# A change to a kernel

A Trainium2 kernel in raw Bass. Each change is traced through the code before it is run; then its result is given, and at the end why.

## The inputs

The reference program's inputs, by name, type and shape:

~~~text
x: float32 [625, 512]
src: int32 [20000]
dst: int32 [20000]
edge_type_8: int32 [20000]
L0_gnn_W_self: float32 [512, 512]
L0_gnn_b_self: float32 [512]
L0_gnn_W_rel: float32 [16, 512, 512]
L0_gnn_b_rel: float32 [16, 512]
L0_ffn_router_w: float32 [8, 512]
L0_ffn_router_b: float32 [8]
L0_ffn_fc1_w: float32 [8, 2048, 512]
L0_ffn_fc1_b: float32 [8, 2048]
L0_ffn_fc2_w: float32 [8, 512, 1024]
L0_ffn_fc2_b: float32 [8, 512]
~~~

## The kernel

This version passes the check below. Parts that the changes do not touch are left out, as marked.

~~~python
from contextlib import ExitStack
import concourse.bass as bass
from concourse import mybir
F32 = mybir.dt.float32
F16 = mybir.dt.float16
I32 = mybir.dt.int32
U32 = mybir.dt.uint32
ACT = mybir.ActivationFunctionType
ALU = mybir.AluOpType
AX_X = mybir.AxisListType.X
P = 128
NODES = 625
D = 512
KD = D // P
NT = (NODES + P - 1) // P
PADDED = NT * P
LAST = NODES - (NT - 1) * P
EDGES = 20000
RELS = 8
EXPERTS = 8
HID = 1024
KH = HID // P
EP = 125
EC = EDGES // EP
EDGE_CHUNKS = (EDGES + NT * (P - 1)) // P
COLS_PER_REL = EC // RELS
COLS_PER_TILE = COLS_PER_REL // NT
RING = 20
HALF = RING // 2
SEG = 2 * COLS_PER_REL
TAIL = EDGE_CHUNKS - 4 * SEG
assert TAIL == 1 and SEG == 2 * RING
CH = 1024
REL_CHUNKS = 2
GNN_CHUNKS = REL_CHUNKS * (2 * RELS + 1)
SLOTS = 12
RAW = 4
TOK = 313
SX = 64.0
SW = 64.0
SH = 64.0
SA = 16.0
LN_EPS = 1e-5
def fc1_order(j):
    return 2 * j + 1 if j < 4 else 4 + j
def build(nc, x, src, dst, rel, gnn_w, b_self, b_rel, router_w, router_b, ffn_w, fc1_b, fc2_b, out):
    with ExitStack() as ctx:
        def sb(name, shape, dt):
            return ctx.enter_context(nc.sbuf_tensor(name, shape, dt))
        def sem(name):
            return ctx.enter_context(nc.semaphore(name))
# ... lines 52 to 56 left out
        w_lo = sb("w_lo", [P, SLOTS, CH], F16)
        def self_sb(t):
            return (w_hi[:, KH + t, :] if t < 4 else w_lo[:, KH, :]).bitcast(F32)
        scratch = sb("scratch", [P, 2 * NT * 1024 + (RING + 1) * 1024 + 20 * 456 + (SEG + 1) * P], F16)
        cut = [0]
        def part(cols):
            cut[0] += cols
            return scratch[:, cut[0] - cols:cut[0]]
        rows_out = part(2 * NT * 1024).rearrange("p (q t c) -> p q t c", q=2, t=NT)
        gathered = part((RING + 1) * 1024).rearrange("p (s c) -> p s c", c=1024)
        sort_hot = part(20 * 456).rearrange("p (s c) -> p s c", c=456)
        dest_hot = part((SEG + 1) * P).rearrange("p (s c) -> p s c", c=P)
        cut[0] = 2 * NT * 1024
        def edge_part(rows, dt):
            return part(2 * rows * EC).bitcast(dt).rearrange("p (n c) -> p n c", c=EC)
        edge_in = edge_part(3, I32)
# ... lines 73 to 75 left out
        place = edge_part(2, F32)
        place_i = edge_part(2, I32)
        lo_i = edge_part(2, I32)
        rel_f = edge_part(1, F32)[:, 0, :]
# ... lines 80 to 87 left out
        glu = part(2 * 2 * 320).bitcast(F32).rearrange("p (c n) -> p c n", c=2)
        cwT = part(2 * PADDED).bitcast(F32)[0:EXPERTS, :]
        xn = sb("xn", [P, 2, D], F32)
        bias_row = sb("bias_row", [P, 2, D], F32)
        b_self_row = sb("b_self_row", [P, D], F32)
        ident = sb("ident", [P, P], F32)
        zeros = sb("zeros", [P, D], F16)
        iota_f = sb("iota_f", [P, 176], F32)
        iota_h = sb("iota_h", [P, 176], F16)
        iota_i = sb("iota_i", [P, 176], I32)
        before = sb("before", [P, P], F32)
        ones = sb("ones", [P, EC], F32)
        stats = sb("stats", [P, NT, 6], F32)
        mv = sb("mv", [P, NT, 2], F32)
        rstd = sb("rstd", [P, NT], F32)
        std = sb("std", [P, NT], F32)
        node_f = sb("node_f", [P, 2, EC], F32)
        code_f = sb("code_f", [P, 2, EC], F32)
        part_sum = sb("part_sum", [P, 2, NT], F32)
        pad_i = sb("pad_i", [P, 2, NT], I32)
        pad_f = sb("pad_f", [P, 2, NT], F32)
# ... lines 109 to 112 left out
        pos_hi = sb("pos_hi", [P, 2 * EC], F32)
        bank_f = sb("bank_f", [1, 2, EDGE_CHUNKS], F32)
        bank_i = sb("bank_i", [1, 2, EDGE_CHUNKS], I32)
        code_i = sb("code_i", [P, EDGE_CHUNKS], I32)
        part_i = sb("part_i", [P, 2, EDGE_CHUNKS], I32)
        dest_f = sb("dest_f", [P, 2, EDGE_CHUNKS], F32)
        row_f = sb("row_f", [P, EDGE_CHUNKS], F32)
        row_rel = sb("row_rel", [P, EDGE_CHUNKS], F32)
        row_idx = sb("row_idx", [P, 2, EDGE_CHUNKS], U32)
# ... lines 122 to 138 left out
        ps = ctx.enter_context(nc.psum_tensor("ps", [P, 8, 512], F32))
        ps_flat = ps[:, :, :].rearrange("p b n -> p (b n)")
        rows_dram = nc.dram_tensor("rows_dram", [2 * RELS * PADDED, 2 * D], F16, kind="Internal").ap()
        rows_by_rel = rows_dram.rearrange("(r t p) c -> p r t c", p=P, t=NT)
        s_x = sem("x_loaded")
        s_xpad = sem("x_pad_zeroed")
        s_edges = sem("edges_loaded")
        s_small = sem("small_loaded")
        s_bias = [sem(f"bias_loaded{q}") for q in range(2)]
        s_raw = [sem(f"w_raw_loaded{s}") for s in range(RAW)]
        s_const = sem("consts_ready")
        s_pool = sem("pool_chain")
        s_dve = sem("dve_chain")
# ... lines 152 to 161 left out
        s_bank = sem("bank_table_ready")
        s_hot = sem("sort_hot_ready")
        s_sorted = sem("column_sorted")
        s_dec = sem("list_decoded")
        s_tr = sem("transformed")
        s_row = sem("row_biased")
        s_rhi = sem("row_hi_ready")
        s_rlo = sem("row_lo_ready")
        s_store = [sem(f"rows_stored{q}") for q in range(2)]
# ... lines 171 to 173 left out
        s_seg = sem("chunk_summed")
# ... lines 175 to 197 left out
        def _(sp):
            for n, a in enumerate((src, dst, rel)):
                sp.dma_start(edge_in[0:EP, n, :], a.rearrange("(p c) -> p c", c=EC)).then_inc(s_edges, 16)
            sp.dma_start(x_sb[:, 0:NT - 1, :],
                         x[0:(NT - 1) * P, :].rearrange("(t p) d -> p t d", p=P)).then_inc(s_x, 16)
            sp.wait_ge(s_xpad, 1)
            sp.dma_start(x_sb[0:LAST - 1, NT - 1, :], x[(NT - 1) * P:NODES - 1, :]).then_inc(s_x, 16)
            sp.dma_start(x_sb[LAST - 1:LAST, NT - 1, :], x[NODES - 1:NODES, :]).then_inc(s_x, 16)
            def load_gnn(chunk, slot):
                sp.dma_start(w_raw[:, slot, :], gnn_w[bass.ds(chunk, 1), :, :].rearrange("a p c -> p (a c)"))\
                    .then_inc(s_raw[slot], 16)
            def load_bias(r, q):
                sp.dma_start(bias_row[:, q, :], b_rel[bass.ds(r, 1), :].to_broadcast([P, D]))\
                    .then_inc(s_bias[q], 16)
            load_gnn(0, 0)
            load_gnn(1, 1)
            load_bias(0, 0)
            sp.dma_start(b_self_row[:, :], b_self.to_broadcast([P, D])).then_inc(s_small, 16)
            sp.dma_start(rw_raw[:, :], router_w).then_inc(s_small, 16)
            sp.dma_start(rb_row[:, :], router_b.to_broadcast([P, EXPERTS])).then_inc(s_small, 16)
            sp.dma_start(b1[:, :], fc1_b).then_inc(s_small, 16)
            sp.dma_start(b2[:, :], fc2_b).then_inc(s_small, 16)
            def relation(r, q, first, last):
                sp.wait_ge(s_wlo, 2 * r + 2)
                load_gnn(2 * r + 2, 2 * (1 - q))
                load_gnn(2 * r + 3, 2 * (1 - q) + 1)
                if not last:
                    if not first:
                        sp.wait_ge(s_row, NT * r)
                    load_bias(r + 1, 1 - q)
                sp.wait_ge(s_rlo, NT * (r + 1))
                sp.dma_start(rows_by_rel[:, bass.ds(r, 1), :, :].rearrange("p r t c -> p (r t) c"),
                             rows_out[:, q, :, :]).then_inc(s_store[q], 16)
            relation(0, 0, True, False)
            relation(1, 1, False, False)
            with sp.Fori(1, RELS - 1) as i:
                relation(2 * i, 0, False, False)
                relation(2 * i + 1, 1, False, False)
            relation(2 * RELS - 2, 0, False, False)
            relation(2 * RELS - 1, 1, False, True)
            with sp.Fori(0, EXPERTS * SLOTS // RAW) as i:
                for s in range(RAW):
                    sp.wait_ge(s_wlo, GNN_CHUNKS - RAW + RAW * i + s + 1)
                    sp.dma_start(w_raw[:, s, :],
                                 ffn_w[bass.ds(RAW * i + s, 1), :, :].rearrange("a p c -> p (a c)"))\
                        .then_inc(s_raw[s], 16)
            for t in range(NT):
                sp.wait_ge(s_comb, NT * EXPERTS + t + 1)
                if t < NT - 1:
                    sp.dma_start(out[t * P:(t + 1) * P, :], acc[:, t, :]).then_inc(s_out, 16)
                else:
                    sp.dma_start(out[t * P:NODES - 1, :], acc[0:LAST - 1, t, :]).then_inc(s_out, 16)
                    sp.dma_start(out[NODES - 1:NODES, :], acc[LAST - 1:LAST, t, :]).then_inc(s_out, 16)
            sp.wait_ge(s_store[0], 16 * RELS)
            sp.wait_ge(s_store[1], 16 * RELS)
            sp.wait_ge(s_out, 16 * (NT + 1))
        @block.gpsimd
        def _(pool):
            links = [0]
            def link(ins):
                links[0] += 1
                ins.then_inc(s_pool, 1)
                pool.wait_ge(s_pool, links[0])
# ... lines 261 to 267 left out
            link(pool.tensor_copy(iota_f[:, :], iota_i[:, :]))
            pool.tensor_copy(iota_h[:, :], iota_f[:, :]).then_inc(s_const, 1)
            pool.memset(zeros[:, :], 0.0).then_inc(s_const, 1)
            pool.memset(ones[:, :], 1.0).then_inc(s_const, 1)
            def gather(l, slot):
                pool.indirect_dma_start(gathered[:, slot, :], None, rows_dram[0:(l + 1) * RELS * PADDED, :],
                                        bass.IndirectOffsetOnAxis(ap=ring_idx[:, slot:slot + 1], axis=0))\
                    .then_inc(s_gat[slot], 16)
            def gather_half(l, a, h, batch, summed):
                if summed is not None:
                    pool.wait_ge(s_seg, summed)
                    pool.sem_inc(s_idx, 1)
                at = l * EDGE_CHUNKS + RING * a + HALF * h
                pool.tensor_copy(ring_idx[:, HALF * h:HALF * h + HALF],
                                 row_idx[:, :, :].rearrange("p l c -> p (l c)")[:, bass.ds(at, HALF)])\
                    .then_inc(s_idx, 1)
                pool.wait_ge(s_idx, batch)
                pool.sem_inc(s_pool, 1)
                for s in range(HALF * h, HALF * h + HALF):
                    gather(l, s)
            turns = EDGE_CHUNKS // RING
            for l in range(2):
# ... lines 290 to 301 left out
                if l == 1:
                    pool.wait_ge(s_seg, EDGE_CHUNKS)
                pool.tensor_copy(ring_idx[:, RING:RING + 1],
                                 row_idx[:, l, EDGE_CHUNKS - 1:EDGE_CHUNKS]).then_inc(s_idx, 1)
                pool.wait_ge(s_idx, first + 4 * (turns - 1) + 1)
                gather(l, RING)
        @block.scalar
        def _(act):
            def split_hi(slot, raw, loaded):
                act.wait_ge(s_raw[raw], loaded)
                act.activation(w_hi[:, slot, :], w_raw[:, raw, :], ACT.Copy, scale=SW).then_inc(s_whi, 1)
            def layer_norm_part(n):
                act.wait_ge(s_var, n + 1)
                act.activation(std[:, :], rstd[:, :], ACT.Sqrt).then_inc(s_std, 1)
                for t in range(NT):
                    act.wait_ge(s_xT, NT * n + t + 1)
                    act.activation(xT_hi[:, :, t * P:(t + 1) * P],
                                   ps[:, 5 + t % 2, :].rearrange("p (k m) -> p k m", k=KD),
                                   ACT.Copy, scale=SX).then_inc(s_xhi, 1)
            layer_norm_part(0)
            split_hi(0, 0, 16)
            split_hi(1, 1, 16)
            act.wait_ge(s_small, 16 * 5)
            act.activation(rw_hi[:, :], rw_raw[:, :], ACT.Copy, scale=SW).then_inc(s_rwh, 1)
            def relation(r, q, i):
                for t in range(NT):
                    if t < 2:
                        slot = 2 * (1 - q) + t
                        if t == 0 and not (isinstance(r, int) and r == 0):
                            act.wait_ge(s_tr, NT * r)
                        split_hi(slot, slot, 16 * (i + 1) + 16 * q)
                    act.wait_ge(s_row, NT * r + t + 1)
                    act.activation(rows_out[:, q, t, 0:D], xn[:, t % 2, :], ACT.Copy, scale=SH)\
                        .then_inc(s_rhi, 1)
            relation(0, 0, 0)
            relation(1, 1, 0)
            with act.Fori(1, RELS) as i:
                relation(2 * i, 0, i)
                relation(2 * i + 1, 1, i)
            for t in range(NT):
                act.wait_ge(s_tr, 2 * RELS * NT + t + 1)
                act.activation(self_sb(t), ps[:, 5 + t % 2, :], ACT.Copy, scale=1.0 / (SX * SW))\
                    .then_inc(s_self, 1)
            def split_ffn(slot, n):
                raw = n[1]
                used = GNN_CHUNKS // RAW + (1 if raw < GNN_CHUNKS % RAW else 0)
                split_hi(slot, raw, 16 * (n[0] + used + 1))
            for j in range(KH):
                split_ffn(j, (j // RAW, j % RAW))
            layer_norm_part(1)
            act.wait_ge(s_dif, 1)
            act.activation(soft[:, 1, :], soft[:, 0, :], ACT.Exp).then_inc(s_exp, 1)
            def expert(e, last):
                for j in range(KH):
                    for c in range(2):
                        act.wait_ge(s_fc1, 16 * e + 2 * j + c + 1)
                        act.sem_inc(s_turn, 1)
                        act.activation(silu[:, c, 0:TOK], ps[:, 2 * c, 0:TOK], ACT.Silu,
                                       bias=b1[:, bass.ds(2 * KH * e + j, 1)], scale=1.0 / (SX * SW))\
                            .then_inc(s_silu, 1)
                        act.wait_ge(s_free1, 16 * e + 2 * j + c + 3)
                        act.activation(aT_hi[:, j, c * TOK:(c + 1) * TOK], glu[:, c, 0:TOK], ACT.Copy,
                                       scale=SA / (SX * SW)).then_inc(s_ahi, 1)
                    if j < 4:
                        n = KH + (j if last else 2 * j)
# ... lines 367 to 374 left out
        def _(dve):
            links = [0]
            def link(ins):
                links[0] += 1
                ins.then_inc(s_dve, 1)
                dve.wait_ge(s_dve, links[0])
            def split_lo(slot, raw, hi_count):
                dve.wait_ge(s_whi, hi_count)
                dve.scalar_tensor_tensor(out=w_lo[:, slot, :], in0=w_raw[:, raw, :], scalar=SW,
                                         in1=w_hi[:, slot, :], op0=ALU.mult, op1=ALU.subtract)\
                    .then_inc(s_wlo, 1)
            def layer_norm_part(n):
                for t in range(NT):
                    if n == 0:
                        if t == 0:
                            dve.wait_ge(s_x, 48)
                    ins = dve.bn_stats(stats[:, t, :], x_sb[:, t, :])
                link(ins)
                for t in range(NT):
                    ins = dve.bn_aggr(mv[:, t, :], stats[:, t, :])
                link(ins)
                dve.tensor_scalar(rstd[:, :], mv[:, :, 1], LN_EPS, None, ALU.add).then_inc(s_var, 1)
                dve.wait_ge(s_std, n + 1)
                link(dve.reciprocal(rstd[:, :], std[:, :]))
                def normalise(t):
                    if t >= 2:
                        dve.wait_ge(s_xT, NT * n + t - 1)
                    dve.tensor_scalar(xn[:, t % 2, :], x_sb[:, t, :], mv[:, t, 0:1], rstd[:, t:t + 1],
                                      ALU.subtract, ALU.mult).then_inc(s_xn, 1)
                def low(t):
                    dve.wait_ge(s_xhi, NT * n + t + 1)
                    dve.scalar_tensor_tensor(
                        out=xT_lo[:, :, t * P:(t + 1) * P],
                        in0=ps[:, 5 + t % 2, :].rearrange("p (k m) -> p k m", k=KD), scalar=SX,
                        in1=xT_hi[:, :, t * P:(t + 1) * P], op0=ALU.mult, op1=ALU.subtract)\
                        .then_inc(s_xlo, 1)
                for t in range(NT):
                    normalise(t)
                    if t >= 1:
                        low(t - 1)
                low(NT - 1)
# ... lines 416 to 419 left out
            E = slice(0, EP)
# ... lines 421 to 423 left out
            link(dve.tensor_scalar(edge_l[E, :, :], edge_in[E, 0:2, :], P - 1, None, ALU.bitwise_and))
            dve.tensor_copy(tile_f[E, :, :], edge_t[E, :, :])
            dve.tensor_copy(place[E, :, :], edge_l[E, :, :])
            dve.tensor_copy(node_f[E, 0, :], edge_in[E, 1, :])
            dve.tensor_copy(node_f[E, 1, :], edge_in[E, 0, :])
            link(dve.tensor_copy(rel_f[E, :], edge_in[E, 2, :]))
            link(dve.tensor_scalar(rel_f[E, :], rel_f[E, :], 256.0, 1.0, ALU.mult, ALU.add))
            for l in range(2):
                dve.tensor_tensor(code_f[E, l, :], place[E, l, :], rel_f[E, :], ALU.add)
            for l in range(2):
                for b in range(NT):
                    ins = dve.tensor_scalar(in_bucket[E, l, b, :], tile_f[E, l, :], float(b), None, ALU.is_equal)
# ... lines 436 to 440 left out
            link(ins)
            dve.tensor_copy(part_sum[E, :, :], running[E, :, :, EC - 1]).then_inc(s_sum, 1)
            dve.wait_ge(s_pre, 1)
            early = ps[:, 7, 0:2 * NT].rearrange("p (l b) -> p l b", l=2)
# ... lines 445 to 474 left out
                    link(dve.scalar_tensor_tensor(out=bank_f[:, l, :], in0=iota_f[0:1, 0:EDGE_CHUNKS],
                                                  scalar=pad_f[0:1, l, b:b + 1], in1=bank_f[:, l, :],
                                                  op0=ALU.is_ge, op1=ALU.add))
            dve.tensor_scalar(bank_i[:, :, :], bank_f[:, :, :], 512.0, None, ALU.mult).then_inc(s_bank, 1)
            def sort_hots(r, t, first):
                if not first:
                    dve.wait_ge(s_sorted, COLS_PER_REL * r + COLS_PER_TILE * (t + 1) - COLS_PER_REL)
                for u in range(COLS_PER_TILE):
                    s = COLS_PER_TILE * t + u
                    col = bass.ds(COLS_PER_REL * r + s, 1)
                    dve.tensor_scalar(sort_hot[E, s, 0:P], iota_h[E, 0:P], pos_lo[E, col], None, ALU.is_equal)
                    for v, value in enumerate((node_f, code_f)):
                        at = P + v * EDGE_CHUNKS
                        ins = dve.tensor_scalar(sort_hot[E, s, at:at + EDGE_CHUNKS], iota_h[E, 0:EDGE_CHUNKS],
                                                pos_hi[E, col],
                                                value[E, :, :].rearrange("p l c -> p (l c)")[:, col],
                                                ALU.is_equal, ALU.mult)
                    ins.then_inc(s_hot, 1)
            def dest_hots(l, j, slots):
                for n, s in enumerate(slots):
                    dve.tensor_scalar(dest_hot[:, s, :], iota_h[:, 0:P], dest_f[:, l, bass.ds(j + n, 1)], None,
                                      ALU.is_equal).then_inc(s_dhot, 1)
            def relation(r, q, first, second, i=None):
                for t in range(NT):
                    if t < 2:
                        slot = 2 * (1 - q) + t
                        split_lo(slot, slot, 2 * r + 3 + t)
                    dve.wait_ge(s_tr, NT * r + t + 1)
                    if t == 0:
                        dve.wait_ge(s_bias[q], 16 * (1 if i is None else i + 1))
                    if not (first and t < 2):
                        dve.wait_ge(s_rlo, NT * r + t - 1)
                    dve.scalar_tensor_tensor(out=xn[:, t % 2, :], in0=ps[:, 5 + t % 2, :],
                                             scalar=1.0 / (SX * SW), in1=bias_row[:, q, :],
                                             op0=ALU.mult, op1=ALU.add).then_inc(s_row, 1)
                    sort_hots(r, t, first)
                    if second is not None:
                        s0 = COLS_PER_REL * q + COLS_PER_TILE * t
                        if second > 0:
                            dve.wait_ge(s_seg, COLS_PER_REL * r + (COLS_PER_TILE * (t + 1) - RELS * COLS_PER_REL - SEG))
                        dest_hots(0, COLS_PER_REL * r + (COLS_PER_TILE * t - RELS * COLS_PER_REL),
                                  range(s0, s0 + COLS_PER_TILE))
                    dve.wait_ge(s_rhi, NT * r + t + 1)
                    if t == 0 and i is not None and not (isinstance(i, int) and i == 0):
                        dve.wait_ge(s_store[q], 16 * i)
                    dve.scalar_tensor_tensor(out=rows_out[:, q, t, D:2 * D], in0=xn[:, t % 2, :], scalar=SH,
                                             in1=rows_out[:, q, t, 0:D], op0=ALU.mult, op1=ALU.subtract)\
                        .then_inc(s_rlo, 1)
            def decode(l):
                dve.wait_ge(s_sorted, EC * (l + 1))
                node = ps[:, 7, 0:EDGE_CHUNKS]
                code = ps[:, 7, EDGE_CHUNKS:2 * EDGE_CHUNKS]
                link(dve.tensor_copy(code_i[:, :], code))
                dve.tensor_scalar(part_i[:, 0, :], code_i[:, :], 255, None, ALU.bitwise_and)
                link(dve.tensor_scalar(part_i[:, 1, :], code_i[:, :], 8, None, ALU.logical_shift_right))
                dve.tensor_scalar(dest_f[:, l, :], part_i[:, 0, :], -1.0, None, ALU.add)
                link(dve.tensor_scalar(row_rel[:, :], part_i[:, 1, :], float(PADDED), float(l * RELS * PADDED),
                                       ALU.mult, ALU.add))
                link(dve.tensor_tensor(row_f[:, :], node, row_rel[:, :], ALU.add))
                link(dve.tensor_copy(row_idx[:, l, :], row_f[:, :]))
                dve.sem_inc(s_dec, 1)
            relation(0, 0, True, None, 0)
            relation(1, 1, False, None, 0)
            with dve.Fori(1, RELS // 2) as i:
                relation(2 * i, 0, False, None, i)
                relation(2 * i + 1, 1, False, None, i)
            decode(0)
            half = RELS // 2
            relation(RELS, 0, False, 0, half)
            relation(RELS + 1, 1, False, 0, half)
            with dve.Fori(half + 1, RELS) as i:
                relation(2 * i, 0, False, 1, i)
                relation(2 * i + 1, 1, False, 1, i)
            dest_hots(0, EDGE_CHUNKS - 1, [SEG])
            decode(1)
            dve.wait_ge(s_tr, NT * (2 * RELS + 1))
            for j in range(KH):
                split_lo(j, j % RAW, GNN_CHUNKS + j + 1)
            dve.wait_ge(s_rwh, 1)
            dve.scalar_tensor_tensor(out=rw_lo[:, :], in0=rw_raw[:, :], scalar=SW, in1=rw_hi[:, :],
                                     op0=ALU.mult, op1=ALU.subtract).then_inc(s_rwl, 1)
            dve.tensor_scalar(b1_s[:, :], b1[:, :], SX * SW, None, ALU.mult)
            dve.wait_ge(s_self, NT)
# ... lines 558 to 560 left out
            with dve.Fori(0, 4) as i:
                for g in range(0, SEG, 4):
                    dve.wait_ge(s_seg, SEG * i + (EDGE_CHUNKS - SEG + g + 4))
                    dest_hots(1, SEG * i + g, range(g, g + 4))
            dest_hots(1, EDGE_CHUNKS - 1, [SEG])
            dve.wait_ge(s_seg, 2 * EDGE_CHUNKS)
            for t in range(NT):
                ins = dve.scalar_tensor_tensor(out=self_sb(t), in0=ps[:, t, :], scalar=1.0 / SH,
                                               in1=self_sb(t), op0=ALU.mult, op1=ALU.add)
            link(ins)
# ... lines 571 to 584 left out
            for t in range(NT):
                ins = dve.max_index(top_i[:, t, :], top[:, t, :], logits[:, t, :])
            dve.tensor_tensor(soft[:, 0, :], top[:, :, 1], top[:, :, 0], ALU.subtract).then_inc(s_dif, 1)
            link(ins) if False else None
            dve.wait_ge(s_exp, 1)
# ... lines 590 to 611 left out
            def expert(e, last):
# ... lines 613 to 629 left out
                for t in range(NT):
                    dve.wait_ge(s_fc2, NT * e + t + 1)
                    dve.scalar_tensor_tensor(out=acc[:, t, :], in0=ps[:, 4 + t % 4, :],
                                             scalar=cw_s[:, bass.ds(NT * e + t, 1)], in1=acc[:, t, :],
                                             op0=ALU.mult, op1=ALU.add).then_inc(s_comb, 1)
            with dve.Fori(0, EXPERTS - 1) as e:
                expert(e, False)
            last_expert(expert)
        @block.tensor
        def _(pe):
            def product(to, lhs, rhs, terms, skip=False):
                n = 0
                for k in terms:
                    (lh, ll), (rh, rl) = lhs(k), rhs(k)
                    for a, b in ((lh, rh), (lh, rl), (ll, rh)):
                        ins = pe.matmul(to, a, b, start=(n == 0), stop=(n == 3 * len(terms) - 1))
                        n += 1
                return ins
            def layer_norm_part(n):
                for t in range(NT):
                    pe.wait_ge(s_xn, NT * n + t + 1)
                    if t >= 2:
                        pe.wait_ge(s_xlo, NT * n + t - 1)
                    for k in range(KD):
                        ins = pe.transpose(ps[:, 5 + t % 2, k * P:(k + 1) * P], xn[:, t % 2, k * P:(k + 1) * P],
                                           ident[:, :])
                    ins.then_inc(s_xT, 1)
# ... lines 657 to 661 left out
            pe.matmul(ps[:, 7, 16:16 + 2 * NT], ones[0:EP, 0:P], part_sum[0:EP, :, :].rearrange("p l b -> p (l b)"),
                      start=True, stop=True).then_inc(s_pre, 1)
            pe.wait_ge(s_bank, 1)
            def sum_chunk(slot, hot, bank, n_gathered, n_hot):
                pe.wait_ge(s_gat[slot], n_gathered)
                pe.wait_ge(s_dhot, n_hot)
                for part_at in range(2):
                    ins = pe.matmul(ps_flat[:, bass.ds(bank, D)], dest_hot[:, hot, :],
                                    gathered[:, slot, part_at * D:(part_at + 1) * D], start=False, stop=True,
                                    skip_group_check=True)
                ins.then_inc(s_seg, 1)
            def bank_of(l, j):
                return pe.value_load(bank_i[0:1, l, bass.ds(j, 1)], min_val=0, max_val=(NT - 1) * 512)
            def relation(r, q, first, fresh, second, i=None):
                for t in range(NT):
                    if t == 0:
                        pe.wait_ge(s_wlo, 2 * r + 2)
                    if first and t < 2:
                        pe.wait_ge(s_xlo, NT)
                    else:
                        pe.wait_ge(s_row, NT * r + t - 1)
                    w = lambda k: 2 * q + k // 2
                    product(ps[:, 5 + t % 2, :],
                            lambda k: (xT_hi[:, k, t * P:(t + 1) * P], xT_lo[:, k, t * P:(t + 1) * P]),
                            lambda k: (w_hi[:, w(k), (k % 2) * D:(k % 2 + 1) * D],
                                       w_lo[:, w(k), (k % 2) * D:(k % 2 + 1) * D]),
                            range(KD)).then_inc(s_tr, 1)
                    for u in range(COLS_PER_TILE):
                        s = COLS_PER_TILE * t + u
                        pe.wait_ge(s_hot, COLS_PER_REL * r + s + 1)
                        pe.matmul(ps[:, 7, 0:2 * EDGE_CHUNKS], sort_hot[0:EP, s, 0:P],
                                  sort_hot[0:EP, s, P:P + 2 * EDGE_CHUNKS],
                                  start=(fresh and s == 0), stop=True, skip_group_check=True).then_inc(s_sorted, 1)
                    if second:
                        first_chunk = COLS_PER_REL * r + (COLS_PER_TILE * t - RELS * COLS_PER_REL)
                        s0 = COLS_PER_REL * q + COLS_PER_TILE * t
                        for u in range(COLS_PER_TILE):
                            bank = bank_of(0, first_chunk + u)
                            sum_chunk((s0 + u) % RING, s0 + u, bank,
                                      32 * i + 16 * (q - RELS + 1), first_chunk + u + 1)
            relation(0, 0, True, True, False)
            relation(1, 1, False, False, False)
            with pe.Fori(1, RELS // 2) as i:
                relation(2 * i, 0, False, False, False)
                relation(2 * i + 1, 1, False, False, False)
            pe.wait_ge(s_dec, 1)
            for t in range(NT):
                ins = pe.matmul(ps[:, t, :], zeros[:, 0:P], zeros[:, :], start=True, stop=True)
            half = RELS // 2
            relation(RELS, 0, False, True, True, half)
            relation(RELS + 1, 1, False, False, True, half)
            with pe.Fori(half + 1, RELS) as i:
                relation(2 * i, 0, False, False, True, i)
                relation(2 * i + 1, 1, False, False, True, i)
            sum_chunk(RING, SEG, bank_of(0, EDGE_CHUNKS - 1), 16, EDGE_CHUNKS)
            pe.wait_ge(s_wlo, GNN_CHUNKS)
            for t in range(NT):
                if t < 2:
                    pe.wait_ge(s_row, 2 * RELS * NT)
                else:
                    pe.wait_ge(s_self, t - 1)
                product(ps[:, 5 + t % 2, :],
                        lambda k: (xT_hi[:, k, t * P:(t + 1) * P], xT_lo[:, k, t * P:(t + 1) * P]),
                        lambda k: (w_hi[:, k // 2, (k % 2) * D:(k % 2 + 1) * D],
                                   w_lo[:, k // 2, (k % 2) * D:(k % 2 + 1) * D]),
                        range(KD)).then_inc(s_tr, 1)
            turns = EDGE_CHUNKS // RING
            with pe.Fori(0, 4) as i:
                for s in range(SEG):
                    sum_chunk(s % RING, s, bank_of(1, SEG * i + s), 32 * i + 16 * (turns + s // RING + 1),
                              SEG * i + (EDGE_CHUNKS + s + 1))
            sum_chunk(RING, SEG, bank_of(1, EDGE_CHUNKS - 1), 32, 2 * EDGE_CHUNKS)
            pe.wait_ge(s_self, NT)
            layer_norm_part(1)
            pe.wait_ge(s_xlo, 2 * NT)
            pe.wait_ge(s_rwl, 1)
            pe.wait_ge(s_dec, 2)
            for t in range(NT):
                ins = product(ps[:, 7, t * EXPERTS:(t + 1) * EXPERTS],
# ... lines 741 to 752 left out
            for t in range(NT):
                if t == 4:
                    pe.wait_ge(s_comb, 1)
                pe.matmul(ps[:, 4 + t % 4, :], cwT[:, t * P:(t + 1) * P], b2[:, :], start=True, stop=True)\
                    .then_inc(s_b2, 1)
            pe.wait_ge(s_wlo, GNN_CHUNKS + KH)
            def expert(e, last):
                for j in range(KH):
                    n = fc1_order(j) - (SLOTS - KH)
# ... lines 762 to 789 left out
def last_expert(expert):
    expert(EXPERTS - 1, True)
def kernel(x, src, dst, edge_type_8, L0_gnn_W_self, L0_gnn_b_self, L0_gnn_W_rel, L0_gnn_b_rel,
# ... lines 793 to 821 left out
    for name, a in named.items():
        a = np.ascontiguousarray(a)
        arrays[f"in_{name}"] = a
        args.append(nc.dram_tensor(f"in_{name}", a.shape, mybir.dt.from_np(a.dtype), kind="ExternalInput").ap())
    args.append(nc.dram_tensor("out_x", (NODES, D), F32, kind="ExternalOutput").ap())
# ... lines 827 to 829 left out
~~~

## The check

Each version is built for the chip and then run in the instruction-level simulator with its race detector on. The run must end, and the outputs must be finite and agree with the reference within bounds. A version can fail by a data race, a semaphore race, a deadlock, NaN or inf, wrong values, a read of memory that it has not written, or a refusal by the build. The simulator fills memory that was never written with NaN and refuses most reads of bytes that still belong to an earlier tile.

## Change 1, to the kernel above

~~~diff
--- before.py
+++ after.py
@@ -34,6 +34,7 @@
 REL_CHUNKS = 2
 GNN_CHUNKS = REL_CHUNKS * (2 * RELS + 1)
 SLOTS = 12
+COUNTS = 400
 RAW = 4
 TOK = 313
 SX = 64.0
@@ -65,6 +66,7 @@
         rows_out = part(2 * NT * 1024).rearrange("p (q t c) -> p q t c", q=2, t=NT)
         gathered = part((RING + 1) * 1024).rearrange("p (s c) -> p s c", c=1024)
         sort_hot = part(20 * 456).rearrange("p (s c) -> p s c", c=456)
+        countT = sort_hot[:, 0:3, :].rearrange("p s c -> p (s c)")[0:2 * RELS, 0:2 * PADDED].bitcast(F32)
         dest_hot = part((SEG + 1) * P).rearrange("p (s c) -> p s c", c=P)
         cut[0] = 2 * NT * 1024
         def edge_part(rows, dt):
@@ -88,8 +90,10 @@
         glu = part(2 * 2 * 320).bitcast(F32).rearrange("p (c n) -> p c n", c=2)
         cwT = part(2 * PADDED).bitcast(F32)[0:EXPERTS, :]
         xn = sb("xn", [P, 2, D], F32)
-        bias_row = sb("bias_row", [P, 2, D], F32)
-        b_self_row = sb("b_self_row", [P, D], F32)
+        b_rel_sb = sb("b_rel_sb", [2 * RELS, D], F32)
+        rel_hot = sb("rel_hot", [P, 2, EDGE_CHUNKS, RELS], F16)
+        count = sb("count", [P, NT, 2 * RELS], F32)
+        b_self_row = w_lo[:, KH + 1, :].bitcast(F32)
         ident = sb("ident", [P, P], F32)
         zeros = sb("zeros", [P, D], F16)
         iota_f = sb("iota_f", [P, 176], F32)
@@ -101,8 +105,8 @@
         mv = sb("mv", [P, NT, 2], F32)
         rstd = sb("rstd", [P, NT], F32)
         std = sb("std", [P, NT], F32)
-        node_f = sb("node_f", [P, 2, EC], F32)
-        code_f = sb("code_f", [P, 2, EC], F32)
+        packed = sb("packed", [P, 2, EC, 2], F16)
+        packed_pair = packed[:, :, :, :].rearrange("p l c v -> p (l c v)").bitcast(F32)
         part_sum = sb("part_sum", [P, 2, NT], F32)
         pad_i = sb("pad_i", [P, 2, NT], I32)
         pad_f = sb("pad_f", [P, 2, NT], F32)
@@ -144,7 +148,6 @@
         s_xpad = sem("x_pad_zeroed")
         s_edges = sem("edges_loaded")
         s_small = sem("small_loaded")
-        s_bias = [sem(f"bias_loaded{q}") for q in range(2)]
         s_raw = [sem(f"w_raw_loaded{s}") for s in range(RAW)]
         s_const = sem("consts_ready")
         s_pool = sem("pool_chain")
@@ -164,7 +167,11 @@
         s_sorted = sem("column_sorted")
         s_dec = sem("list_decoded")
         s_tr = sem("transformed")
-        s_row = sem("row_biased")
+        s_brel = sem("b_rel_loaded")
+        s_cnt = sem("counts_ready")
+        s_cntt = sem("counts_transposed")
+        s_cntc = sem("countT_copied")
+        s_bsum = sem("biases_summed")
         s_rhi = sem("row_hi_ready")
         s_rlo = sem("row_lo_ready")
         s_store = [sem(f"rows_stored{q}") for q in range(2)]
@@ -206,35 +213,24 @@
             def load_gnn(chunk, slot):
                 sp.dma_start(w_raw[:, slot, :], gnn_w[bass.ds(chunk, 1), :, :].rearrange("a p c -> p (a c)"))\
                     .then_inc(s_raw[slot], 16)
-            def load_bias(r, q):
-                sp.dma_start(bias_row[:, q, :], b_rel[bass.ds(r, 1), :].to_broadcast([P, D]))\
-                    .then_inc(s_bias[q], 16)
             load_gnn(0, 0)
             load_gnn(1, 1)
-            load_bias(0, 0)
+            sp.dma_start(b_rel_sb[:, :], b_rel).then_inc(s_brel, 16)
             sp.dma_start(b_self_row[:, :], b_self.to_broadcast([P, D])).then_inc(s_small, 16)
             sp.dma_start(rw_raw[:, :], router_w).then_inc(s_small, 16)
             sp.dma_start(rb_row[:, :], router_b.to_broadcast([P, EXPERTS])).then_inc(s_small, 16)
             sp.dma_start(b1[:, :], fc1_b).then_inc(s_small, 16)
             sp.dma_start(b2[:, :], fc2_b).then_inc(s_small, 16)
-            def relation(r, q, first, last):
+            def relation(r, q):
                 sp.wait_ge(s_wlo, 2 * r + 2)
                 load_gnn(2 * r + 2, 2 * (1 - q))
                 load_gnn(2 * r + 3, 2 * (1 - q) + 1)
-                if not last:
-                    if not first:
-                        sp.wait_ge(s_row, NT * r)
-                    load_bias(r + 1, 1 - q)
                 sp.wait_ge(s_rlo, NT * (r + 1))
                 sp.dma_start(rows_by_rel[:, bass.ds(r, 1), :, :].rearrange("p r t c -> p (r t) c"),
                              rows_out[:, q, :, :]).then_inc(s_store[q], 16)
-            relation(0, 0, True, False)
-            relation(1, 1, False, False)
-            with sp.Fori(1, RELS - 1) as i:
-                relation(2 * i, 0, False, False)
-                relation(2 * i + 1, 1, False, False)
-            relation(2 * RELS - 2, 0, False, False)
-            relation(2 * RELS - 1, 1, False, True)
+            with sp.Fori(0, RELS) as i:
+                relation(2 * i, 0)
+                relation(2 * i + 1, 1)
             with sp.Fori(0, EXPERTS * SLOTS // RAW) as i:
                 for s in range(RAW):
                     sp.wait_ge(s_wlo, GNN_CHUNKS - RAW + RAW * i + s + 1)
@@ -330,9 +326,11 @@
                         if t == 0 and not (isinstance(r, int) and r == 0):
                             act.wait_ge(s_tr, NT * r)
                         split_hi(slot, slot, 16 * (i + 1) + 16 * q)
-                    act.wait_ge(s_row, NT * r + t + 1)
-                    act.activation(rows_out[:, q, t, 0:D], xn[:, t % 2, :], ACT.Copy, scale=SH)\
-                        .then_inc(s_rhi, 1)
+                    act.wait_ge(s_tr, NT * r + t + 1)
+                    if t == 0 and not (isinstance(i, int) and i == 0):
+                        act.wait_ge(s_store[q], 16 * i)
+                    act.activation(rows_out[:, q, t, 0:D], ps[:, 5 + (q + t) % 2, :], ACT.Copy,
+                                   scale=SH / (SX * SW)).then_inc(s_rhi, 1)
             relation(0, 0, 0)
             relation(1, 1, 0)
             with act.Fori(1, RELS) as i:
@@ -424,12 +422,12 @@
             link(dve.tensor_scalar(edge_l[E, :, :], edge_in[E, 0:2, :], P - 1, None, ALU.bitwise_and))
             dve.tensor_copy(tile_f[E, :, :], edge_t[E, :, :])
             dve.tensor_copy(place[E, :, :], edge_l[E, :, :])
-            dve.tensor_copy(node_f[E, 0, :], edge_in[E, 1, :])
-            dve.tensor_copy(node_f[E, 1, :], edge_in[E, 0, :])
+            dve.tensor_copy(packed[E, 0, :, 0], edge_in[E, 1, :])
+            dve.tensor_copy(packed[E, 1, :, 0], edge_in[E, 0, :])
             link(dve.tensor_copy(rel_f[E, :], edge_in[E, 2, :]))
             link(dve.tensor_scalar(rel_f[E, :], rel_f[E, :], 256.0, 1.0, ALU.mult, ALU.add))
             for l in range(2):
-                dve.tensor_tensor(code_f[E, l, :], place[E, l, :], rel_f[E, :], ALU.add)
+                dve.tensor_tensor(packed[E, l, :, 1], place[E, l, :], rel_f[E, :], ALU.add)
             for l in range(2):
                 for b in range(NT):
                     ins = dve.tensor_scalar(in_bucket[E, l, b, :], tile_f[E, l, :], float(b), None, ALU.is_equal)
@@ -475,7 +473,7 @@
                     link(dve.scalar_tensor_tensor(out=bank_f[:, l, :], in0=iota_f[0:1, 0:EDGE_CHUNKS],
                                                   scalar=pad_f[0:1, l, b:b + 1], in1=bank_f[:, l, :],
                                                   op0=ALU.is_ge, op1=ALU.add))
-            dve.tensor_scalar(bank_i[:, :, :], bank_f[:, :, :], 512.0, None, ALU.mult).then_inc(s_bank, 1)
+            dve.tensor_copy(bank_i[:, :, :], bank_f[:, :, :]).then_inc(s_bank, 1)
             def sort_hots(r, t, first):
                 if not first:
                     dve.wait_ge(s_sorted, COLS_PER_REL * r + COLS_PER_TILE * (t + 1) - COLS_PER_REL)
@@ -483,30 +481,18 @@
                     s = COLS_PER_TILE * t + u
                     col = bass.ds(COLS_PER_REL * r + s, 1)
                     dve.tensor_scalar(sort_hot[E, s, 0:P], iota_h[E, 0:P], pos_lo[E, col], None, ALU.is_equal)
-                    for v, value in enumerate((node_f, code_f)):
-                        at = P + v * EDGE_CHUNKS
-                        ins = dve.tensor_scalar(sort_hot[E, s, at:at + EDGE_CHUNKS], iota_h[E, 0:EDGE_CHUNKS],
-                                                pos_hi[E, col],
-                                                value[E, :, :].rearrange("p l c -> p (l c)")[:, col],
-                                                ALU.is_equal, ALU.mult)
-                    ins.then_inc(s_hot, 1)
+                    dve.tensor_scalar(sort_hot[E, s, P:P + 2 * EDGE_CHUNKS].bitcast(F32), iota_f[E, 0:EDGE_CHUNKS],
+                                      pos_hi[E, col], packed_pair[E, col], ALU.is_equal, ALU.mult)\
+                        .then_inc(s_hot, 1)
             def dest_hots(l, j, slots):
                 for n, s in enumerate(slots):
                     dve.tensor_scalar(dest_hot[:, s, :], iota_h[:, 0:P], dest_f[:, l, bass.ds(j + n, 1)], None,
                                       ALU.is_equal).then_inc(s_dhot, 1)
-            def relation(r, q, first, second, i=None):
+            def relation(r, q, first, second):
                 for t in range(NT):
                     if t < 2:
                         slot = 2 * (1 - q) + t
                         split_lo(slot, slot, 2 * r + 3 + t)
-                    dve.wait_ge(s_tr, NT * r + t + 1)
-                    if t == 0:
-                        dve.wait_ge(s_bias[q], 16 * (1 if i is None else i + 1))
-                    if not (first and t < 2):
-                        dve.wait_ge(s_rlo, NT * r + t - 1)
-                    dve.scalar_tensor_tensor(out=xn[:, t % 2, :], in0=ps[:, 5 + t % 2, :],
-                                             scalar=1.0 / (SX * SW), in1=bias_row[:, q, :],
-                                             op0=ALU.mult, op1=ALU.add).then_inc(s_row, 1)
                     sort_hots(r, t, first)
                     if second is not None:
                         s0 = COLS_PER_REL * q + COLS_PER_TILE * t
@@ -515,15 +501,13 @@
                         dest_hots(0, COLS_PER_REL * r + (COLS_PER_TILE * t - RELS * COLS_PER_REL),
                                   range(s0, s0 + COLS_PER_TILE))
                     dve.wait_ge(s_rhi, NT * r + t + 1)
-                    if t == 0 and i is not None and not (isinstance(i, int) and i == 0):
-                        dve.wait_ge(s_store[q], 16 * i)
-                    dve.scalar_tensor_tensor(out=rows_out[:, q, t, D:2 * D], in0=xn[:, t % 2, :], scalar=SH,
-                                             in1=rows_out[:, q, t, 0:D], op0=ALU.mult, op1=ALU.subtract)\
-                        .then_inc(s_rlo, 1)
+                    dve.scalar_tensor_tensor(out=rows_out[:, q, t, D:2 * D], in0=ps[:, 5 + (q + t) % 2, :],
+                                             scalar=SH / (SX * SW), in1=rows_out[:, q, t, 0:D],
+                                             op0=ALU.mult, op1=ALU.subtract).then_inc(s_rlo, 1)
             def decode(l):
                 dve.wait_ge(s_sorted, EC * (l + 1))
-                node = ps[:, 7, 0:EDGE_CHUNKS]
-                code = ps[:, 7, EDGE_CHUNKS:2 * EDGE_CHUNKS]
+                node = ps[:, 7, 0:2 * EDGE_CHUNKS:2]
+                code = ps[:, 7, 1:2 * EDGE_CHUNKS:2]
                 link(dve.tensor_copy(code_i[:, :], code))
                 dve.tensor_scalar(part_i[:, 0, :], code_i[:, :], 255, None, ALU.bitwise_and)
                 link(dve.tensor_scalar(part_i[:, 1, :], code_i[:, :], 8, None, ALU.logical_shift_right))
@@ -531,21 +515,23 @@
                 link(dve.tensor_scalar(row_rel[:, :], part_i[:, 1, :], float(PADDED), float(l * RELS * PADDED),
                                        ALU.mult, ALU.add))
                 link(dve.tensor_tensor(row_f[:, :], node, row_rel[:, :], ALU.add))
-                link(dve.tensor_copy(row_idx[:, l, :], row_f[:, :]))
-                dve.sem_inc(s_dec, 1)
-            relation(0, 0, True, None, 0)
-            relation(1, 1, False, None, 0)
+                for v in range(RELS):
+                    dve.tensor_scalar(rel_hot[:, l, :, v], part_i[:, 1, :], float(v), None, ALU.is_equal)
+                dve.tensor_copy(row_idx[:, l, :], row_f[:, :]).then_inc(s_dec, 1)
+            relation(0, 0, True, None)
+            relation(1, 1, False, None)
             with dve.Fori(1, RELS // 2) as i:
-                relation(2 * i, 0, False, None, i)
-                relation(2 * i + 1, 1, False, None, i)
+                relation(2 * i, 0, False, None)
+                relation(2 * i + 1, 1, False, None)
             decode(0)
             half = RELS // 2
-            relation(RELS, 0, False, 0, half)
-            relation(RELS + 1, 1, False, 0, half)
+            relation(RELS, 0, False, 0)
+            relation(RELS + 1, 1, False, 0)
             with dve.Fori(half + 1, RELS) as i:
-                relation(2 * i, 0, False, 1, i)
-                relation(2 * i + 1, 1, False, 1, i)
+                relation(2 * i, 0, False, 1)
+                relation(2 * i + 1, 1, False, 1)
             dest_hots(0, EDGE_CHUNKS - 1, [SEG])
+            dve.wait_ge(s_seg, EDGE_CHUNKS)
             decode(1)
             dve.wait_ge(s_tr, NT * (2 * RELS + 1))
             for j in range(KH):
@@ -564,6 +550,12 @@
                     dest_hots(1, SEG * i + g, range(g, g + 4))
             dest_hots(1, EDGE_CHUNKS - 1, [SEG])
             dve.wait_ge(s_seg, 2 * EDGE_CHUNKS)
+            dve.tensor_scalar(count[:, :, :], ps[:, 7, COUNTS:COUNTS + 2 * RELS * NT].rearrange(
+                "p (t r) -> p t r", t=NT), SH, None, ALU.mult).then_inc(s_cnt, 1)
+            dve.wait_ge(s_cntt, 1)
+            dve.tensor_copy(countT[:, 0:4 * P], ps[0:2 * RELS, 5, :])
+            dve.tensor_copy(countT[:, 4 * P:], ps[0:2 * RELS, 6, 0:P]).then_inc(s_cntc, 1)
+            dve.wait_ge(s_bsum, 1)
             for t in range(NT):
                 ins = dve.scalar_tensor_tensor(out=self_sb(t), in0=ps[:, t, :], scalar=1.0 / SH,
                                                in1=self_sb(t), op0=ALU.mult, op1=ALU.add)
@@ -662,26 +654,29 @@
             pe.matmul(ps[:, 7, 16:16 + 2 * NT], ones[0:EP, 0:P], part_sum[0:EP, :, :].rearrange("p l b -> p (l b)"),
                       start=True, stop=True).then_inc(s_pre, 1)
             pe.wait_ge(s_bank, 1)
-            def sum_chunk(slot, hot, bank, n_gathered, n_hot):
+            def sum_chunk(slot, hot, of, n_gathered, n_hot):
                 pe.wait_ge(s_gat[slot], n_gathered)
                 pe.wait_ge(s_dhot, n_hot)
+                l, j, tile = of
                 for part_at in range(2):
-                    ins = pe.matmul(ps_flat[:, bass.ds(bank, D)], dest_hot[:, hot, :],
-                                    gathered[:, slot, part_at * D:(part_at + 1) * D], start=False, stop=True,
-                                    skip_group_check=True)
-                ins.then_inc(s_seg, 1)
+                    pe.matmul(ps_flat[:, bass.ds(tile * D, D)], dest_hot[:, hot, :],
+                              gathered[:, slot, part_at * D:(part_at + 1) * D], start=False, stop=True,
+                              skip_group_check=True)
+                pe.matmul(ps_flat[:, bass.ds(tile * (2 * RELS) + (7 * 512 + COUNTS + RELS * l), RELS)],
+                          dest_hot[:, hot, :], rel_hot[:, l, bass.ds(j, 1), :].rearrange("p a r -> p (a r)"),
+                          start=False, stop=True, skip_group_check=True).then_inc(s_seg, 1)
             def bank_of(l, j):
-                return pe.value_load(bank_i[0:1, l, bass.ds(j, 1)], min_val=0, max_val=(NT - 1) * 512)
-            def relation(r, q, first, fresh, second, i=None):
+                return l, j, pe.value_load(bank_i[0:1, l, bass.ds(j, 1)], min_val=0, max_val=NT - 1)
+            def relation(r, q, first, second, i=None):
                 for t in range(NT):
                     if t == 0:
                         pe.wait_ge(s_wlo, 2 * r + 2)
                     if first and t < 2:
                         pe.wait_ge(s_xlo, NT)
                     else:
-                        pe.wait_ge(s_row, NT * r + t - 1)
+                        pe.wait_ge(s_rlo, NT * r + t - 1)
                     w = lambda k: 2 * q + k // 2
-                    product(ps[:, 5 + t % 2, :],
+                    product(ps[:, 5 + (q + t) % 2, :],
                             lambda k: (xT_hi[:, k, t * P:(t + 1) * P], xT_lo[:, k, t * P:(t + 1) * P]),
                             lambda k: (w_hi[:, w(k), (k % 2) * D:(k % 2 + 1) * D],
                                        w_lo[:, w(k), (k % 2) * D:(k % 2 + 1) * D]),
@@ -691,7 +686,7 @@
                         pe.wait_ge(s_hot, COLS_PER_REL * r + s + 1)
                         pe.matmul(ps[:, 7, 0:2 * EDGE_CHUNKS], sort_hot[0:EP, s, 0:P],
                                   sort_hot[0:EP, s, P:P + 2 * EDGE_CHUNKS],
-                                  start=(fresh and s == 0), stop=True, skip_group_check=True).then_inc(s_sorted, 1)
+                                  start=False, stop=True, skip_group_check=True).then_inc(s_sorted, 1)
                     if second:
                         first_chunk = COLS_PER_REL * r + (COLS_PER_TILE * t - RELS * COLS_PER_REL)
                         s0 = COLS_PER_REL * q + COLS_PER_TILE * t
@@ -699,25 +694,26 @@
                             bank = bank_of(0, first_chunk + u)
                             sum_chunk((s0 + u) % RING, s0 + u, bank,
                                       32 * i + 16 * (q - RELS + 1), first_chunk + u + 1)
-            relation(0, 0, True, True, False)
-            relation(1, 1, False, False, False)
+            pe.matmul(ps[:, 7, :], zeros[:, 0:P], zeros[:, :], start=True, stop=True)
+            relation(0, 0, True, False)
+            relation(1, 1, False, False)
             with pe.Fori(1, RELS // 2) as i:
-                relation(2 * i, 0, False, False, False)
-                relation(2 * i + 1, 1, False, False, False)
+                relation(2 * i, 0, False, False)
+                relation(2 * i + 1, 1, False, False)
             pe.wait_ge(s_dec, 1)
-            for t in range(NT):
-                ins = pe.matmul(ps[:, t, :], zeros[:, 0:P], zeros[:, :], start=True, stop=True)
+            for t in (*range(NT), 7):
+                pe.matmul(ps[:, t, :], zeros[:, 0:P], zeros[:, :], start=True, stop=True)
             half = RELS // 2
-            relation(RELS, 0, False, True, True, half)
-            relation(RELS + 1, 1, False, False, True, half)
+            relation(RELS, 0, False, True, half)
+            relation(RELS + 1, 1, False, True, half)
             with pe.Fori(half + 1, RELS) as i:
-                relation(2 * i, 0, False, False, True, i)
-                relation(2 * i + 1, 1, False, False, True, i)
+                relation(2 * i, 0, False, True, i)
+                relation(2 * i + 1, 1, False, True, i)
             sum_chunk(RING, SEG, bank_of(0, EDGE_CHUNKS - 1), 16, EDGE_CHUNKS)
             pe.wait_ge(s_wlo, GNN_CHUNKS)
             for t in range(NT):
                 if t < 2:
-                    pe.wait_ge(s_row, 2 * RELS * NT)
+                    pe.wait_ge(s_rlo, 2 * RELS * NT)
                 else:
                     pe.wait_ge(s_self, t - 1)
                 product(ps[:, 5 + t % 2, :],
@@ -732,6 +728,17 @@
                               SEG * i + (EDGE_CHUNKS + s + 1))
             sum_chunk(RING, SEG, bank_of(1, EDGE_CHUNKS - 1), 32, 2 * EDGE_CHUNKS)
             pe.wait_ge(s_self, NT)
+            pe.wait_ge(s_cnt, 1)
+            for t in range(NT):
+                to = ps[0:2 * RELS, 5, t * P:(t + 1) * P] if t < 4 else ps[0:2 * RELS, 6, 0:P]
+                ins = pe.transpose(to, count[:, t, :], ident[:, :])
+            ins.then_inc(s_cntt, 1)
+            pe.wait_ge(s_cntc, 1)
+            pe.wait_ge(s_brel, 16)
+            for t in range(NT):
+                ins = pe.matmul(ps[:, t, :], countT[:, t * P:(t + 1) * P], b_rel_sb[:, :], start=False, stop=True,
+                                skip_group_check=True)
+            ins.then_inc(s_bsum, 1)
             layer_norm_part(1)
             pe.wait_ge(s_xlo, 2 * NT)
             pe.wait_ge(s_rwl, 1)
~~~

### Trace

1. The diff in order.
- `COUNTS = 400`; `countT` is a view of `sort_hot` slots 0..2.
- `bias_row`, `node_f`, `code_f` go; `b_rel_sb`, `rel_hot`, `count`, `packed`/`packed_pair` come. `b_self_row` becomes `w_lo` slot 9.
- `s_bias`, `s_row` go; `s_brel`, `s_cnt`, `s_cntt`, `s_cntc`, `s_bsum` come.
- SP: no bias loads, one `b_rel` load, one `Fori(0, RELS)`.
- ACT: the high half of rows is read from PSUM bank `5 + (q + t) % 2`, with a store wait.
- DVE: packed sort values, bank table 0..4, low half from PSUM, strided decode, `rel_hot`, a wait before `decode(1)`, a count tail.
- PE: bank 7 zeroed twice, a third matmul per chunk, new bank parity, count transposes and bias matmuls.

2. Constants. `EDGE_CHUNKS` = 20635 // 128 = 161, EC = 160, 20 columns per relation, 4 per tile. A hot slot needs 128 + 322 = 450 of 456 columns. Counts take 400..479 of bank 7, clear of sort columns 0..321 and inside 512.

3. Does the packed scalar survive fp32 arithmetic? The low half is the node (at most 624), the high half `place + 256*rel + 1`, at most 1920. Both are exact in fp16. Code 1 is 0x3C00 and 1920 is 0x6780, so the pair read as fp32 is normal and finite. Times 1.0 it keeps every bit; times 0.0 it gives zero halves. The scalar is `packed_pair[E, col]`, fp32 like `pos_hi`. The slot stride is 912 bytes and the offset 256, both multiples of 4. The fp16 matmul then puts node at column 2c and code at 2c+1, which `0:2 * EDGE_CHUNKS:2` and `1:...:2` read.

4. Is `packed` written before it is read? Component 0 comes from `edge_in`, component 1 from `place` and the linked `rel_f`, on partitions 0..124. Both precede `link(ins)` on the in-order DVE queue, and the reads use `E`.

5. Bank parity. With NT = 5 and g = 5r + t, g is congruent to r + t, hence to q + t, modulo 2. Relation 0 uses 5,6,5,6,5 and relation 1 uses 6,5,6,5,6. PE waits `s_rlo >= NT * r + t - 1` = g - 1, so tile g-2 has been read by DVE. At g = 5 (r = 1, t = 0) it waits 4: tiles 0..3 are consumed, and tile 3 held bank 6. DVE waits `s_rhi` for g + 1, so the ACT read of that tile has ended. ACT may read g+1 beside DVE reading g, but in the other bank. For g = 0, 1 `s_xlo >= 5` covers both banks. The self product waits `s_rlo >= 80`, then `s_self`.

6. The DVE waits removed from `relation` were `s_tr`, `s_bias`, `s_rlo`, `s_store`. Can `split_lo` overwrite weights in use? It waits `s_whi >= 2r + 3`, and that increment follows ACT's `act.wait_ge(s_tr, NT * r)`. Can `rows_out` be overwritten before its store ends? ACT waits `s_store[q] >= 16 * i` at t = 0 and DVE writes after `s_rhi`. At r = 2, i = 1: 16, the store of relation 0. At r = 15, i = 7: 112, seven stores of q = 1. The next store needs `s_rlo` from those later writes, so it cannot supply the count.

7. Does the loop still progress? For g, PE needs DVE iteration g-2; that needs ACT on g-2; that needs product g-2. `s_hot` comes from `sort_hots(r, t)`, before DVE waits `s_rhi` in the same iteration; `s_sorted` and `s_seg` waits refer to older slots. SP needs `s_wlo >= 2r + 2` then `s_rlo`, with r running 0..15 as before. No cycle.

8. Bank 7 bits and readers. PE waits `s_bank`, which DVE raises after its early reads, then writes 512 zero columns with `start=True`. All bits are set and later `start=False` matmuls add, as the Trainium skill's PSUM page states. Are `zeros` ready this early? PE already used `ones` in the preceding matmul, and Pool increments `s_const` for `zeros` before the one for `ones`; the wait itself is in left-out lines. At half way PE waits `s_dec >= 1`, now on the last DVE instruction of `decode(0)`. The PSUM reads precede it in order (`row_f` is linked), and so do the `rel_hot` writes.

9. Can `decode(1)` read bank 7 while PE adds counts? All layer 0 chunks end at `s_seg` = 161, which DVE now awaits. The last needs `s_dhot` = 161, from `dest_hots(0, EDGE_CHUNKS - 1, [SEG])` just above the wait, and gather RING of layer 0. PE then touches banks 5 and 6 only until `s_dhot >= 162`, incremented after `decode(1)`. That collision closes, and the wait makes no cycle.

10. Count addresses: tile 4, layer 1 gives 64 + 3584 + 400 + 8 = 4056, eight wide to 4064, inside bank 7. The tile register is 0..4 and `tile * D` gives the old address. Padding entries have code 0, destination -1, so a zero `dest_hot` row: they add no count.

11. Tail. DVE waits `s_seg >= 322`, writes `count` times SH. PE waits `s_self >= 5` and `s_cnt`, transposes [128,16] to [16,128] in banks 5 and 6; ACT's reads there ended. DVE copies 512 + 128 columns; `countT` holds 640 fp32 of 1368 fp16 columns. Its old readers, the sort matmuls, ended before `decode(1)`. PE waits `s_cntc` and `s_brel >= 16`, then adds K = 16 fp32 products onto banks 0..4, whose bits the zero matmuls set. DVE waits `s_bsum` before reading; its 1/SH undoes SH. The transposes of `layer_norm_part(1)` reach bank 5 after `s_cntc`. Router logits in bank 7 come after `s_cnt`.

12. Is the mathematics equal? Each edge once added its relation's bias; count times bias gives the same sum, with index `8 * l + rel` matching b_rel row r.

13. `b_self_row` in `w_lo` slot 9: GNN splits write slots 0..3, the eight preload splits 0..7, `self_sb(4)` slot 8. Its reader is not printed, presumably after `s_self`; FFN slot 9 is refilled in the expert code. `s_small` still gets five loads.

14. Space: 4096 + 2048 + 1280 + 1280 = 8704 bytes go; 2048 + 5152 + 320 + 1280 = 8800 come, net +96 per partition. The total cannot be formed from the printed lines.

15. Weighing. No printed line gives a fault. The riskiest new access is the count matmul in bank 7 beside `decode(1)`, closed by `dve.wait_ge(s_seg, EDGE_CHUNKS)`. Remaining doubt lies in the 96 extra bytes, in register use for the two dynamic PSUM offsets, and in the unprinted reader of `b_self_row`. The version is expected to pass.

Verdict before the run: it passes the check (chance of passing: 80 in 100).

### Result

The version passed the check.

## Why change 1 passed

A near version failed with a data race:

~~~text
PsumBankConflict: PSUM bank conflict (core 0): DVE READ(ps) and the earlier PE WRITE(ps) both use PSUM bank 7, partitions 0-31, and nothing orders them: the earlier instruction is PE instruction #1783 and engine DVE is only synchronized with PE instructions through #1777.
Prior Instruction I-7489 :  PE Matmult out=[dt.float32@ps_set:R[PE_tmp_7487][[4096, 128], [1, 8]]] in=[dt.float16@rel_hot_set:R[PE_tmp_7479][[2576, 128], [1, 8]], dt.float16@scratch_set+45600:[[46112, 128], [1, 128]]] start_tensor_calc=False stop_tensor_calc=True tile_size=(128, 128) tile_position=(0, 0)  update:S[chunk_summed]++1
[cut]
~~~

From that version to this one:

~~~diff
--- before.py
+++ after.py
@@ -532,4 +532,5 @@
                 relation(2 * i + 1, 1, False, 1)
             dest_hots(0, EDGE_CHUNKS - 1, [SEG])
+            dve.wait_ge(s_seg, EDGE_CHUNKS)
             decode(1)
             dve.wait_ge(s_tr, NT * (2 * RELS + 1))
~~~

The riskiest place is bank 7. Before the change `sum_chunk` wrote only banks 0 to 4, so `decode(1)`, which reads bank 7, needed only its wait on `s_sorted`. Now each chunk ends in a count matmul into bank 7 at column `COUNTS` and up.

`decode(1)` waits for `s_sorted` at 320. PE issues its last sort matmuls before the last layer 0 chunks, so that count leaves count matmuls outstanding. `dve.wait_ge(s_seg, EDGE_CHUNKS)` waits for all 161. PE's next bank 7 write needs `s_dhot` at 162, which DVE raises only after `decode(1)`. The wait cannot block itself, since the 161st `dest_hots` stands above it.

The near version differs only by that line. Its message names a PE `Matmult` with an eight-wide output, input `rel_hot_set` and `update:S[chunk_summed]++1`: the count matmul. DVE was synchronized with PE only through #1777, and the write was #1783. The message does not name the DVE reader beyond `READ(ps)` in bank 7. The added wait stands directly before `decode(1)`, and the next printed DVE read of bank 7, for `count`, already waits for `s_seg` at 322, so the reader that the added line protects is `decode(1)`.

The deciding rule is in the message and in the Trainium skill's PSUM page: two engines must not access one bank and quadrant at once, even at different columns. On the chip the page gives error `PSUM_COLLISION` and mostly wrong data for the reader; the near version was not run there.

The trace in hindsight. Step 9 decided it: it named the collision of `decode(1)` with the counts, closed it by the `s_seg` wait at 161 and excluded a cycle. Step 13 guessed the reader of `b_self_row` ("presumably after `s_self`") and its refill in the expert code. Step 8 left PE's wait for `zeros` to unprinted lines, and step 14 could form no space total, only the net of +96 bytes, which recounts correctly. The pass settles, for build and simulator, the space, the two dynamic PSUM offsets and the `b_self_row` reader.

To carry over. When a change adds a matmul output to a PSUM bank and quadrant that another engine already reads, list every read there and check that it is ordered against the new writes as well as the old ones (its wait covers those before it, and those after it wait for the read), even where the columns are disjoint.
